# A change to a kernel

A Trainium2 kernel in Tile. Each change is traced through the code before it is run; then its result is given, and at the end why.

## The reference

~~~python
import numpy as np
import jax
import jax.numpy as jnp
def _softmax(x, axis=-1):
    return jax.nn.softmax(x, axis=axis)
def _gelu(x):
    return jax.nn.gelu(x, approximate=True)
def _silu(x):
    return jax.nn.silu(x)
def _sigmoid(x):
    return jax.nn.sigmoid(x)
def _layernorm(x, axis=-1, eps=1e-05):
    m = jnp.mean(x, axis=axis, keepdims=True)
    v = jnp.var(x, axis=axis, keepdims=True)
    return (x - m) / jnp.sqrt(v + eps)
def _scatter_add(tgt, idx, src, axis=0):
    return tgt.at[idx].add(src)
def _segment_sum(src, seg, n):
    return jax.ops.segment_sum(src, seg, n)
kernel_name = 'mk_macaron_d1_jaxref_r4_c5503c'
def setup_inputs(seed: int=0):
    np.random.seed(seed)
    _w = jnp.asarray
    def _L0_attn_setup():
        import jax, jax.numpy as jnp
        import numpy as np
        from jax import lax
        BLOCK_LEN = 128
        NEG_INF = -1000000000.0
        key = jax.random.key(seed)
        ks = jax.random.split(key, 8)
        N, L, Dm = (2, 2048, 1024)
        W, H, dh = (256, 16, 64)
        s = lambda fan: 1.0 / np.sqrt(fan)
        return {'inputs': jax.random.normal(ks[0], (N, L, Dm), jnp.float32), 'conv_w': jax.random.normal(ks[1], (3, Dm, 3 * W), jnp.float32) * s(3 * Dm), 'conv_b': jnp.zeros((3 * W,), jnp.float32), 'wq': jax.random.normal(ks[2], (W, H, dh), jnp.float32) * s(W), 'bq': jnp.zeros((H, dh), jnp.float32), 'wk': jax.random.normal(ks[3], (W, H, dh), jnp.float32) * s(W), 'bk': jnp.zeros((H, dh), jnp.float32), 'wv': jax.random.normal(ks[4], (W, H, dh), jnp.float32) * s(W), 'bv': jnp.zeros((H, dh), jnp.float32), 'wo': jax.random.normal(ks[5], (H, dh, W), jnp.float32) * s(H * dh), 'bo': jnp.zeros((W,), jnp.float32), 'proj_w': jax.random.normal(ks[6], (W, Dm), jnp.float32) * s(W), 'proj_b': jnp.zeros((Dm,), jnp.float32)}
    _L0_attn_in = _L0_attn_setup()
    def _L0_ffn_setup():
        import jax, jax.numpy as jnp
        import numpy as np
        @jax.custom_vjp
        def ste_sign(w):
            return jnp.sign(w)
        def _ste_fwd(w):
            return (jnp.sign(w), w)
        def _ste_bwd(w, g):
            mask = ((w > -1) & (w < 1)).astype(g.dtype)
            return (g * mask,)
        ste_sign.defvjp(_ste_fwd, _ste_bwd)
        key = jax.random.key(seed)
        k = jax.random.split(key, 6)
        B, S, H, O, E = (4, 512, 1024, 1024, 8)
        return {'x': jax.random.normal(k[0], (B, S, H), dtype=jnp.float32), 'weight': jax.random.normal(k[1], (O, H), dtype=jnp.float32) * 0.02, 'bias': jax.random.normal(k[2], (O,), dtype=jnp.float32) * 0.02, 'gate_w': jax.random.normal(k[3], (E, H), dtype=jnp.float32) * 0.02, 'in_channel_scale': jax.random.normal(k[4], (E, H), dtype=jnp.float32), 'out_channel_scale': jax.random.normal(k[5], (E, O), dtype=jnp.float32)}
    _L0_ffn_in = _L0_ffn_setup()
    _d = {'L0_attn_inputs': _L0_attn_in['inputs'], 'L0_attn_conv_w': _L0_attn_in['conv_w'], 'L0_attn_conv_b': _L0_attn_in['conv_b'], 'L0_attn_wq': _L0_attn_in['wq'], 'L0_attn_bq': _L0_attn_in['bq'], 'L0_attn_wk': _L0_attn_in['wk'], 'L0_attn_bk': _L0_attn_in['bk'], 'L0_attn_wv': _L0_attn_in['wv'], 'L0_attn_bv': _L0_attn_in['bv'], 'L0_attn_wo': _L0_attn_in['wo'], 'L0_attn_bo': _L0_attn_in['bo'], 'L0_attn_proj_w': _L0_attn_in['proj_w'], 'L0_attn_proj_b': _L0_attn_in['proj_b'], 'L0_ffn_weight': _L0_ffn_in['weight'], 'L0_ffn_bias': _L0_ffn_in['bias'], 'L0_ffn_gate_w': _L0_ffn_in['gate_w'], 'L0_ffn_in_channel_scale': _L0_ffn_in['in_channel_scale'], 'L0_ffn_out_channel_scale': _L0_ffn_in['out_channel_scale']}
    _x0 = _d['L0_attn_inputs']
    _d['L0_attn_inputs'] = jax.random.normal(jax.random.fold_in(jax.random.key(seed), 1), (1, 2048, 1024), dtype=_x0.dtype)
    del _x0
    return _d
def reference(L0_attn_inputs, L0_attn_conv_w, L0_attn_conv_b, L0_attn_wq, L0_attn_bq, L0_attn_wk, L0_attn_bk, L0_attn_wv, L0_attn_bv, L0_attn_wo, L0_attn_bo, L0_attn_proj_w, L0_attn_proj_b, L0_ffn_weight, L0_ffn_bias, L0_ffn_gate_w, L0_ffn_in_channel_scale, L0_ffn_out_channel_scale):
    def _L0_attn_ref(inputs, conv_w, conv_b, wq, bq, wk, bk, wv, bv, wo, bo, proj_w, proj_b):
        import jax, jax.numpy as jnp
        import numpy as np
        from jax import lax
        BLOCK_LEN = 128
        NEG_INF = -1000000000.0
        N, L, Dm = inputs.shape
        x = lax.conv_general_dilated(inputs, conv_w, window_strides=(1,), padding='SAME', dimension_numbers=('NWC', 'WIO', 'NWC')) + conv_b
        q, k, v = jnp.split(x, 3, axis=-1)
        W_ = q.shape[-1]
        nb = L // BLOCK_LEN
        q = q.reshape(N * nb, BLOCK_LEN, W_)
        k = k.reshape(N * nb, BLOCK_LEN, W_)
        v = v.reshape(N * nb, BLOCK_LEN, W_)
        dh = wq.shape[-1]
        qh = jnp.einsum('btd,dhe->bthe', q, wq) + bq
        kh = jnp.einsum('btd,dhe->bthe', k, wk) + bk
        vh = jnp.einsum('btd,dhe->bthe', v, wv) + bv
        scale = 1.0 / jnp.sqrt(jnp.asarray(dh, qh.dtype))
        scores = jnp.einsum('bqhe,bkhe->bhqk', qh * scale, kh)
        causal = jnp.tril(jnp.ones((BLOCK_LEN, BLOCK_LEN), bool))
        scores = jnp.where(causal, scores, NEG_INF)
        p = jax.nn.softmax(scores, axis=-1)
        o = jnp.einsum('bhqk,bkhe->bqhe', p, vh)
        o = jnp.einsum('bqhe,hed->bqd', o, wo) + bo
        o = o.reshape(N, L, W_)
        return o @ proj_w + proj_b
    def _L0_ffn_ref(x, weight, bias, gate_w, in_channel_scale, out_channel_scale):
        import jax, jax.numpy as jnp
        import numpy as np
        @jax.custom_vjp
        def ste_sign(w):
            return jnp.sign(w)
        def _ste_fwd(w):
            return (jnp.sign(w), w)
        def _ste_bwd(w, g):
            mask = ((w > -1) & (w < 1)).astype(g.dtype)
            return (g * mask,)
        ste_sign.defvjp(_ste_fwd, _ste_bwd)
        B, S, H = x.shape
        xf = x.reshape(-1, H)
        router_logits = xf @ gate_w.T
        routing = jax.nn.softmax(router_logits.astype(jnp.float32), axis=1).astype(x.dtype)
        in_scale = routing @ in_channel_scale
        out_scale = routing @ out_channel_scale
        wb = ste_sign(weight)
        out = xf * in_scale @ wb.T * out_scale + bias
        return out.reshape(B, S, -1)
    x = L0_attn_inputs
    x = x + 0.5 * _L0_ffn_ref(_layernorm(x, axis=-1), L0_ffn_weight, L0_ffn_bias, L0_ffn_gate_w, L0_ffn_in_channel_scale, L0_ffn_out_channel_scale)
    x = x + _L0_attn_ref(_layernorm(x, axis=-1), L0_attn_conv_w, L0_attn_conv_b, L0_attn_wq, L0_attn_bq, L0_attn_wk, L0_attn_bk, L0_attn_wv, L0_attn_bv, L0_attn_wo, L0_attn_bo, L0_attn_proj_w, L0_attn_proj_b)
    x = x + 0.5 * _L0_ffn_ref(_layernorm(x, axis=-1), L0_ffn_weight, L0_ffn_bias, L0_ffn_gate_w, L0_ffn_in_channel_scale, L0_ffn_out_channel_scale)
    return x
_drawn_inputs = setup_inputs
def setup_inputs(seed=0):
    import zlib
    import numpy as np
    out = dict(_drawn_inputs(seed))
    spreads = {'L0_attn_conv_b': (0.0, 0.1),
     'L0_attn_bq': (0.0, 0.8),
     'L0_attn_bk': (0.0, 0.8),
     'L0_attn_bv': (0.0, 0.1),
     'L0_attn_bo': (0.0, 0.1),
     'L0_attn_proj_b': (0.0, 0.1)}
    factors = {'L0_ffn_bias': 8.0}
    for name, (base, spread) in spreads.items():
        noise = np.random.default_rng([zlib.crc32(name.encode()), seed]).standard_normal(out[name].shape)
        drawn = base * np.exp(spread * noise) if base else spread * noise
        out[name] = jnp.asarray(drawn.astype(out[name].dtype))
    for name, factor in factors.items():
        out[name] = (out[name] * factor).astype(out[name].dtype)
    return out
~~~

## The kernel

This version passes the check below.

~~~python
from contextlib import ExitStack
import concourse.bass as bass
import concourse.tile as tile
from concourse import mybir
from concourse.bass import ds, ts
from concourse.masks import make_identity
from concourse._compat import with_exitstack
F32 = mybir.dt.float32
F32R = mybir.dt.float32r
DRAM = bass.MemoryType.DRAM
AF = mybir.ActivationFunctionType
ALU = mybir.AluOpType
AX = mybir.AxisListType
PSUM = bass.MemoryType.PSUM
P = 128
NB = 512
EPS = 1e-5
NEG_INF = -1.0e9
@with_exitstack
def kernel_body(
    ctx: ExitStack,
    tc: tile.TileContext,
    x: bass.AP,
    conv_w: bass.AP,
    conv_b: bass.AP,
    wq: bass.AP,
    bq: bass.AP,
    wk: bass.AP,
    bk: bass.AP,
    wv: bass.AP,
    bv: bass.AP,
    wo: bass.AP,
    bo: bass.AP,
    proj_w: bass.AP,
    proj_b: bass.AP,
    weight_t: bass.AP,
    bias: bass.AP,
    gate_t: bass.AP,
    ics: bass.AP,
    ocs: bass.AP,
    out: bass.AP,
):
    nc = tc.nc
    T, D = x.shape
    E = ics.shape[0]
    W, HE = wq.shape
    DH = 64
    NT = T // P
    DC = D // P
    NW = conv_w.shape[0]
    WC = W // P
    NHP = HE // P
    NG = T // NB
    BPG = NB // P
    NH2 = D // NB
    QC = 32
    QSCALE = 1.0 / (DH**0.5)
    def pool(stack, name, bufs, **kw):
        return stack.enter_context(tc.tile_pool(name=name, bufs=bufs, reuse_waits="tile", **kw))
    const = pool(ctx, "const", 1)
    spill = pool(ctx, "spill", 1, space=DRAM)
    small = pool(ctx, "small", 4)
    banks = {n: pool(ctx, f"ps_{n}", 2, space=PSUM) for n in ("mm", "acc", "tr", "sm")}
    def bank(kind, shape, name):
        return banks[kind].tile(shape, F32, name=name, tag=kind)
    fw = pool(ctx, "fw", 1)
    sw = fw.tile([P, DC, D], F32R, name="sw")
    tables = fw.tile([P, NB], F32R, name="tables")
    assert NH2 == 2 and 16 * E == P
    hbias = fw.tile([P, D], F32, name="hbias")
    b1 = ctx.enter_context(ExitStack())
    cwp = pool(b1, "cwp", 6)
    up = pool(b1, "up", 1)
    vp05 = pool(b1, "vp05", 1)
    tf = b1.enter_context(ExitStack())
    xlp = pool(tf, "xlp", 2, side="right")
    vsp = pool(tf, "vsp", 1, side="right")
    ring = b1.enter_context(ExitStack())
    xring = pool(ring, "xring", 7, side="right")
    xwp = pool(ring, "xwp", 3, side="right")
    xnp = pool(ring, "xnp", 2, side="right")
    x1 = {}
    def load_x(t):
        x1[t] = xring.tile([P, D], F32, name=f"x1_{t}", tag="x1")
        nc.sync.dma_start(out=x1[t], in_=x[ts(t, P), :])
    def pin(ins):
        tc.keep_in_program_order(ins)
    ident = const.tile([P, P], F32, name="ident")
    make_identity(nc, ident)
    nhalf = const.tile([P, 1], F32, name="nhalf")
    nc.gpsimd.memset(nhalf, -0.5)
    gate_sb = const.tile([P, DC, QC], F32, name="gate_sb")
    nc.gpsimd.memset(gate_sb, 0.0)
    halves = const.tile([1, P], F32, name="halves")
    nc.gpsimd.memset(halves, 0.5)
    fold = const.tile([P, E], F32, name="fold")
    lower = const.tile([P, 1], F32, name="lower")
    sides = const.tile([P, 1], F32, name="sides")
    def small_constants():
        nc.vector.tensor_copy(fold, ident[:, 0:E])
        for j in range(1, 4):
            nc.vector.tensor_tensor(fold, fold, ident[:, ds(j * QC, E)], ALU.add)
        half = ident.rearrange("p (g h j) -> p g h j", g=4, h=2)[:, :, 1, :]
        nc.vector.tensor_reduce(lower, half, AX.XY, ALU.add)
        nc.vector.tensor_scalar(sides, lower, -2.0, 1.0, ALU.mult, ALU.add)
    def table_loads(tmp):
        raw = tmp[:, 0, 0:NB]
        for n, src in enumerate((ics, ocs)):
            for h in range(NH2):
                nc.gpsimd.dma_start(
                    out=raw[ts(2 * n + h, QC), :],
                    in_=src[:, ts(h, NB)].unsqueeze(0).broadcast_to([4, E, NB]),
                )
        return raw
    def table_terms(raw, upper):
        nc.vector.tensor_scalar(raw, raw, lower, None, ALU.mult)
        nc.vector.scalar_tensor_tensor(tables, upper.bitcast(F32), sides, raw, ALU.mult, ALU.add)
    conv_b_sb = const.tile([P, NW], F32, name="conv_b_sb")
    bq_sb = const.tile([P, NHP], F32, name="bq_sb")
    bk_sb = const.tile([P, NHP], F32, name="bk_sb")
    bv_sb = const.tile([P, NHP], F32, name="bv_sb")
    bo_sb = const.tile([P, WC], F32, name="bo_sb")
    def normalize(dst, src, name, pinned=False, on_vector=False):
        stats = small.tile([P, NH2, 6], F32, name=f"st_{name}", tag="stats")
        for h in range(NH2):
            ins = nc.vector.bn_stats(out=stats[:, h, :], in_=src[:, ts(h, NB)])
            if pinned:
                pin(ins)
        mv = small.tile([P, 2], F32, name=f"mv_{name}", tag="mv")
        nc.vector.bn_aggr(out=mv, in_=stats)
        rstd = small.tile([P, 1], F32, name=f"rs_{name}", tag="rstd")
        nc.vector.tensor_scalar(rstd, mv[:, 1:2], EPS, None, ALU.add)
        nc.gpsimd.tensor_tensor(rstd, rstd, nhalf, ALU.pow)
        if on_vector:
            nc.vector.tensor_scalar(dst, src, mv[:, 0:1], rstd, ALU.subtract, ALU.mult)
            return
        shift = small.tile([P, 1], F32, name=f"sh_{name}", tag="shift")
        nc.gpsimd.tensor_scalar(shift, mv[:, 0:1], rstd, -1.0, ALU.mult, ALU.mult)
        nc.scalar.activation(dst, src, AF.Identity, bias=shift, scale=rstd)
    class Ffn:
        def __init__(self, name, work, xnp, first, end, row, ahead, after, beside):
            self.name, self.work, self.xnp, self.first, self.end = name, work, xnp, first, end
            self.row, self.ahead, self.after, self.beside = row, ahead, after, beside
            self.xns, self.xnTs, self.lgps, self.routs, self.rTs, self.oscs, self.ys = ({} for _ in range(7))
        def norm(self, t, pinned=False, on_vector=False):
            for n in range(t, min(t + 2, self.end)):
                self.ahead(n)
            self.xns[t] = self.xnp.tile([P, D], F32, name=f"xn_{self.name}_{t}", tag="xn")
            normalize(self.xns[t], self.row(t), f"{self.name}_{t}", pinned, on_vector)
        def add_bias(self, t):
            nc.gpsimd.dma_start(out=self.row(t), in_=hbias, accum_op=ALU.add)
        def transpose(self, t, copy=nc.scalar.copy):
            xn = self.xns.pop(t)
            xnT = self.work.tile([P, DC, P], F32, name=f"xnT_{self.name}_{t}", tag="xnT", bufs=3)
            for h in range(DC // 4):
                tr = bank("tr", [P, 4, P], f"tr_{self.name}_{t}_{h}")
                for c in range(4):
                    nc.tensor.transpose(tr[:, c, :], xn[:, ts(4 * h + c, P)], ident)
                copy(xnT[:, 4 * h : 4 * h + 4, :], tr)
            self.xnTs[t] = xnT
        def gate(self, t):
            xnT = self.xnTs[t]
            lgp = bank("sm", [P, P], f"lgp_{self.name}_{t}")
            for c in range(DC):
                nc.tensor.matmul(
                    lgp[ts(c % 4, QC), :],
                    lhsT=gate_sb[:, c, :],
                    rhs=xnT[:, c, :],
                    start=(c < 4),
                    stop=(c >= DC - 4),
                )
            lgs = small.tile([P, P], F32, name=f"lgs_{self.name}_{t}", tag="lgs", bufs=2)
            nc.scalar.copy(lgs, lgp)
            self.lgps[t] = lgs
        def route(self, t):
            lg = bank("sm", [P, E], f"lg_{self.name}_{t}")
            nc.tensor.matmul(lg, lhsT=self.lgps.pop(t), rhs=fold, start=True, stop=True)
            nmax = small.tile([P, 1], F32, name=f"nm_{self.name}_{t}", tag="nmax")
            nc.vector.tensor_reduce(nmax, lg, AX.X, ALU.max, negate=True)
            rout = small.tile([P, E], F32, name=f"ro_{self.name}_{t}", tag="rout")
            rsum = small.tile([P, 1], F32, name=f"rsum_{self.name}_{t}", tag="rsum")
            nc.scalar.activation(rout, lg, AF.Exp, bias=nmax, accum_out=rsum)
            nc.vector.reciprocal(rsum, rsum)
            rhl = small.tile([P, 8, 2, E], F32R, name=f"rhl_{self.name}_{t}", tag="rhl")
            copies = rout.unsqueeze(1).broadcast_to([P, 8, E])
            nc.vector.tensor_scalar(rhl[:, :, 0, :], copies, rsum, None, ALU.mult)
            nc.vector.scalar_tensor_tensor(
                rhl[:, :, 1, :], copies, rsum, rhl[:, :, 0, :].bitcast(F32), ALU.mult, ALU.subtract
            )
            self.routs[t] = rhl
        def turn(self, t):
            rt = bank("sm", [P, P], f"rt_{self.name}_{t}")
            nc.tensor.transpose(rt, self.routs.pop(t).bitcast(F32).rearrange("p a b e -> p (a b e)"), ident)
            rT = small.tile([P, P], F32R, name=f"rT_{self.name}_{t}", tag="rT", bufs=2)
            nc.vector.tensor_copy(rT, rt)
            self.rTs[t] = rT
        def scale(self, t, copy=nc.scalar.copy):
            xnT, rT = self.xnTs.pop(t), self.rTs[t]
            yhl = self.work.tile([P, 2, DC, P], F32R, name=f"y_{self.name}_{t}", tag="y")
            scs = [bank("tr", [P, 4, P], f"is_{self.name}_{t}_{h}") for h in range(NH2)]
            for c in range(4):
                for h, sc in enumerate(scs):
                    nc.tensor.matmul(
                        sc[:, c, :],
                        lhsT=tables[ts(h, QC), ts(c, P)],
                        rhs=rT[ts(h, QC), :],
                        start=True,
                        stop=True,
                    )
            for h, sc in enumerate(scs):
                y = xnT[:, 4 * h : 4 * h + 4, :]
                nc.vector.tensor_tensor(y, y, sc, ALU.mult)
                yh, yl = (yhl[:, n, 4 * h : 4 * h + 4, :] for n in range(2))
                copy(yh, y)
                nc.gpsimd.tensor_tensor(yl, y, yh.bitcast(F32), ALU.subtract)
            self.ys[t] = yhl
        def out_scale(self, t):
            rT = self.rTs.pop(t)
            osc = self.work.tile([P, D], F32, name=f"os_{self.name}_{t}", tag="osc")
            pos = [bank("acc", [P, NB], f"po_{self.name}_{t}_{h}") for h in range(NH2)]
            for h, po in enumerate(pos):
                rows = ts(NH2 + h, QC)
                nc.tensor.matmul(po, lhsT=rT[rows, :], rhs=tables[rows, :], start=True, stop=True)
            for h, po in enumerate(pos):
                nc.scalar.mul(osc[:, ts(h, NB)], po, 0.5)
            self.oscs[t] = osc
        def main(self, t, *halves, between=None):
            y, osc, xrow = self.ys[t], self.oscs[t], self.row(t)
            pms = {h: bank("mm", [P, NB], f"pm_{self.name}_{t}_{h}") for h in halves}
            for c in range(DC):
                if between and c == DC - 2:
                    between()
                for h, pm in pms.items():
                    for n in range(2):
                        nc.tensor.matmul(
                            pm,
                            lhsT=y[:, n, c, :],
                            rhs=sw[:, c, ts(h, NB)],
                            start=(c == 0 and n == 0),
                            stop=(c == DC - 1 and n == 1),
                        )
            for h, pm in pms.items():
                o, xt = osc[:, ts(h, NB)], xrow[:, ts(h, NB)]
                nc.vector.tensor_tensor(pm, pm, o, ALU.mult)
                nc.vector.tensor_tensor(xt, xt, pm, ALU.add)
            if NH2 - 1 in pms:
                del self.ys[t], self.oscs[t]
        def fill(self):
            a = self.first
            return [
                lambda: (self.norm(a), self.add_bias(a), self.norm(a + 1, True), self.add_bias(a + 1)),
                lambda: self.on(self.transpose, a),
                lambda: self.on(self.gate, a),
                lambda: (self.on(self.route, a), self.on(self.transpose, a + 1)),
                lambda: (self.on(self.turn, a), self.on(self.gate, a + 1)),
                lambda: (self.on(self.scale, a), self.on(self.out_scale, a)),
                lambda: (self.on(self.route, a + 1), self.norm(a + 2, True), self.add_bias(a + 2)),
                lambda: (self.on(self.transpose, a + 2), self.on(self.turn, a + 1)),
                lambda: (self.on(self.gate, a + 2), self.norm(a + 3, True), self.add_bias(a + 3)),
            ]
        def on(self, stage, t, *more):
            if self.first <= t < self.end:
                stage(t, *more)
        def run(self):
            for t in range(self.first, self.end):
                self.on(self.norm, t + 4, t == self.first)
                self.on(self.add_bias, t + 4)
                if t + 1 not in self.ys:
                    self.on(self.scale, t + 1)
                self.on(self.route, t + 2)
                begun = t not in self.ys
                if not begun:
                    self.main(t, 0)
                self.on(self.transpose, t + 3)
                self.on(self.out_scale, t + 1)
                if not begun:
                    self.main(t, 1)
                self.on(self.turn, t + 2)
                self.on(self.gate, t + 3)
                self.on(self.after, t - 1)
                self.beside(t)
    NK = 6
    SCALES = (1.0 / 4, -1.0 / 6, -1.0 / 6, 1.0 / 24, 1.0 / 24, 1.0)
    HALVES = 2
    TH = T // HALVES
    NQ = TH // 4
    QT = P // 4
    TPH = NT // HALVES
    ROW = QT + 1
    LEFT, RIGHT = 3 * ROW - 1, QT
    win_dram = [spill.tile([P, DC, 4 * ROW], F32, name=f"win_{t}") for t in range(NT)]
    v_dram = [spill.tile([P, NK, TPH, DC * QT], F32, name=f"v_{half}") for half in range(HALVES)]
    x2, xws, xls, V = {}, {}, {}, {}
    def next_x(t):
        if t not in x1:
            load_x(t)
    def window(t):
        if t not in xws:
            xws[t] = xwp.tile([P, DC, 4 * ROW], F32, name=f"xw_{t}", tag="xw")
            nc.gpsimd.memset(xws[t][:, :, 2 * ROW - 1 :: 2 * ROW], 0.0)
            if t == 0:
                nc.gpsimd.memset(xws[t][:, :, LEFT : LEFT + 1], 0.0)
            if t == NT - 1:
                nc.gpsimd.memset(xws[t][:, :, RIGHT : RIGHT + 1], 0.0)
        return xws[t]
    def norm_transpose(t):
        xn = xnp.tile([P, D], F32, name=f"x2n_{t}", tag="xn")
        x2[t] = spill.tile([P, D], F32, name=f"x2_{t}")
        nc.sync.dma_start(out=x2[t], in_=x1[t])
        normalize(xn, x1.pop(t), f"x2_{t}")
        xw = window(t)
        for h in range(DC // 4):
            tr = bank("acc", [P, 4, P], f"tr2_{t}_{h}")
            for c in range(4):
                nc.tensor.transpose(tr[:, c, :], xn[:, ts(4 * h + c, P)], ident)
            rows4 = xw[:, 4 * h : 4 * h + 4, :].rearrange("p c (k q) -> p c k q", q=ROW)
            nc.scalar.copy(rows4[:, :, :, 0:QT], tr.rearrange("p c (q k) -> p c k q", k=4))
        if t > 0:
            nc.gpsimd.tensor_copy(xws[t - 1][:, :, RIGHT : RIGHT + 1], xw[:, :, 0:1])
            nc.sync.dma_start(out=win_dram[t - 1], in_=xws.pop(t - 1))
        if t + 1 < NT:
            nc.gpsimd.tensor_copy(window(t + 1)[:, :, LEFT : LEFT + 1], xw[:, :, LEFT + QT : LEFT + ROW])
        else:
            nc.sync.dma_start(out=win_dram[t], in_=xws.pop(t))
    def load_window(t):
        xls[t] = xlp.tile([P, DC, 4 * ROW], F32, name=f"xl_{t}", tag="xl")
        nc.sync.dma_start(out=xls[t], in_=win_dram[t])
    def transform(n):
        t, second = divmod(n, 2)
        if not second:
            vs = vsp.tile([P, NK, DC, QT], F32, name=f"vs_{t}", tag="vs")
            xls[t] = xls[t], vs
        xl, vs = xls[t]
        d = [xl[:, :, ds(at, QT)] for at in (LEFT, 0, ROW, 2 * ROW, LEFT + 1, 1)]
        v = [vs[:, k, :, :] for k in range(NK)]
        tmp = vsp.tile([P, DC, QT], F32, name=f"vt_{n}", tag="vt")
        if not second:
            nc.vector.scalar_tensor_tensor(v[1], d[2], -4.0, d[4], ALU.mult, ALU.add)
            nc.vector.scalar_tensor_tensor(tmp, d[1], -4.0, d[3], ALU.mult, ALU.add)
            nc.vector.tensor_tensor(v[2], v[1], tmp, ALU.subtract)
            nc.vector.tensor_tensor(v[1], v[1], tmp, ALU.add)
            nc.vector.tensor_tensor(v[3], d[4], d[2], ALU.subtract)
            nc.vector.tensor_tensor(v[0], d[0], d[2], ALU.subtract)
        else:
            nc.vector.scalar_tensor_tensor(v[0], v[0], 4.0, v[3], ALU.mult, ALU.add)
            nc.vector.tensor_tensor(tmp, d[3], d[1], ALU.subtract)
            nc.vector.scalar_tensor_tensor(v[4], tmp, -2.0, v[3], ALU.mult, ALU.add)
            nc.vector.scalar_tensor_tensor(v[3], tmp, 2.0, v[3], ALU.mult, ALU.add)
            nc.vector.tensor_tensor(v[5], d[5], d[3], ALU.subtract)
            nc.vector.scalar_tensor_tensor(v[5], tmp, -4.0, v[5], ALU.mult, ALU.add)
            nc.sync.dma_start(
                out=v_dram[t // TPH][:, :, t % TPH, :], in_=vs.rearrange("p k c q -> p k (c q)")
            )
    def beside(t):
        for n in range(2 * TPH):
            if t == 4 + n * 11 // (2 * TPH):
                transform(n)
        for n in range(TPH):
            if t + 1 == 4 + 2 * n * 11 // (2 * TPH):
                load_window(n)
        if t == NT - 3:
            load_g(0, 0)
            load_g(0, 1)
        if t == NT - 2:
            load_v(0, vp05, (0, 5))
    def load_v(half, vp, ks):
        for k in ks:
            V[half, k] = vp.tile([P, TPH, DC, QT], F32, name=f"v_{half}_{k}", tag=f"v{k}")
            nc.sync.dma_start(out=V[half, k].rearrange("p t c q -> p t (c q)"), in_=v_dram[half][:, k])
    gs, us = {}, {}
    def load_g(half, w):
        for j in range(3):
            gs[half, w, j] = cwp.tile([P, DC, P], F32, name=f"g_{half}_{w}_{j}", tag="cw")
            nc.sync.dma_start(out=gs[half, w, j], in_=conv_w[w, :, j])
    qkv_dram = [[spill.tile([P, TH], F32, name=f"qkv_{half}_{w}") for w in range(NW)] for half in range(HALVES)]
    def taps(half, w, ks):
        g = [gs[half, w, j] for j in range(3)]
        u = us.setdefault((half, w), {})
        for k in ks:
            u[k] = up.tile([P, DC, P], F32, name=f"u_{half}_{w}_{k}", tag=f"u{k}")
        su = up.tile([P, DC, P], F32, name=f"su_{half}_{w}_{ks[0]}", tag="su")
        if ks[0] == 1:
            pin(nc.vector.tensor_tensor(su, g[0], g[2], ALU.add))
            nc.vector.tensor_tensor(u[1], su, g[1], ALU.add)
            nc.vector.tensor_tensor(u[2], su, g[1], ALU.subtract)
        else:
            nc.vector.scalar_tensor_tensor(su, g[2], 4.0, g[0], ALU.mult, ALU.add)
            nc.vector.scalar_tensor_tensor(u[3], g[1], 2.0, su, ALU.mult, ALU.add)
            nc.vector.scalar_tensor_tensor(u[4], g[1], -2.0, su, ALU.mult, ALU.add)
    PAIRS = ((0, 5), (1, 2), (3, 4))
    def conv(half, mp):
        order = [(w, i) for w in range(NW) for i in range(len(PAIRS))]
        if half == 0:
            order.insert(1, order.pop(len(PAIRS)))
        ms = {}
        for at, (w, i) in enumerate(order):
            m = ms.setdefault(w, {})
            acc = bank("mm" if at % 2 == 0 else "acc", [P, 2, NQ], f"cv_{half}_{w}_{i}")
            for n, k in enumerate(PAIRS[i]):
                uk = gs[half, w, 0 if k == 0 else 2] if i == 0 else us[half, w][k]
                for c in range(DC):
                    nc.tensor.matmul(
                        acc[:, n, :].rearrange("p (t q) -> p t q", q=QT),
                        lhsT=uk[:, c, :],
                        rhs=V[half, k][:, :, c, :],
                        start=(c == 0),
                        stop=(c == DC - 1),
                    )
            for n, k in enumerate(PAIRS[i]):
                m[k] = mp.tile([P, NQ], F32, name=f"m_{half}_{w}_{k}", tag=f"m{k}", bufs=2 if i == 0 else 1)
                if k == 1:
                    nc.scalar.activation(
                        m[k], acc[:, n, :], AF.Identity, bias=conv_b_sb[:, w : w + 1], scale=SCALES[k]
                    )
                else:
                    nc.scalar.mul(m[k], acc[:, n, :], SCALES[k])
            if i == len(PAIRS) - 1:
                if half + 1 < HALVES or w + 2 < NW:
                    load_g(half + (w + 2) // NW, (w + 2) % NW)
                ahead = divmod(half * NW + w + 1, NW)
                if ahead[0] < HALVES:
                    taps(*ahead, (1, 2))
                y = mp.tile([P, NQ, 4], F32, name=f"y4_{half}_{w}", tag="y4")
                pp, rr = (mp.tile([P, NQ], F32, name=f"c_{half}_{w}_{n}", tag=f"c{n}", bufs=1) for n in range(2))
                qq, ss = m[2], m[4]
                nc.vector.tensor_tensor(pp, m[1], m[2], ALU.add)
                nc.vector.tensor_tensor(qq, m[1], m[2], ALU.subtract)
                nc.vector.tensor_tensor(rr, m[3], m[4], ALU.add)
                nc.vector.tensor_tensor(ss, m[3], m[4], ALU.subtract)
                nc.vector.tensor_tensor(m[0], m[0], pp, ALU.add)
                nc.vector.tensor_tensor(y[:, :, 0], m[0], rr, ALU.add)
                nc.vector.scalar_tensor_tensor(y[:, :, 1], ss, 2.0, qq, ALU.mult, ALU.add)
                nc.vector.scalar_tensor_tensor(y[:, :, 2], rr, 4.0, pp, ALU.mult, ALU.add)
                nc.vector.tensor_tensor(m[5], m[5], qq, ALU.add)
                nc.vector.scalar_tensor_tensor(y[:, :, 3], ss, 8.0, m[5], ALU.mult, ALU.add)
                nc.sync.dma_start(out=qkv_dram[half][w], in_=y.rearrange("p q j -> p (q j)"))
                if ahead[0] < HALVES:
                    taps(*ahead, (3, 4))
            if half == 0 and at < 2 * TPH:
                transform(2 * TPH + at)
                if at % 2 == 0 and at + 2 < 2 * TPH:
                    load_window(TPH + at // 2 + 1)
    def begin(ffn, work):
        raws = {}
        def load_raw(c):
            raws[c] = cwp.tile([P, D], F32, name=f"raw_{c}", tag="cw")
            nc.sync.dma_start(out=raws[c], in_=weight_t[ts(c, P), :])
        def sign(*chunks):
            for c in chunks:
                nc.scalar.activation(sw[:, c, :], raws[c], AF.Sign)
        tmp = work.tile([P, 2, D], F32, name="tables_raw", tag="y")
        upper = work.tile([P, 2, D], F32R, name="tables_upper", tag="y")[:, 0, 0:NB]
        rows = work.tile([P, D], F32, name="gate_rows", tag="osc")[0:DC, :]
        brow = work.tile([P, D], F32, name="bias_row", tag="osc")[0:1, :]
        nc.scalar.dma_start(out=rows, in_=gate_t.rearrange("(c p) e -> c (p e)", p=P))
        nc.scalar.dma_start(out=brow, in_=bias)
        load_x(0)
        load_x(1)
        for c in range(6):
            load_raw(c)
        load_x(2)
        raw = table_loads(tmp)
        small_constants()
        gt = bank("sm", [P, E, DC], "gt")
        for e in range(E):
            nc.tensor.transpose(gt[:, e, :], rows.rearrange("c (p e) -> c e p", e=E)[:, e, :], ident[0:DC, 0:DC])
        nc.scalar.copy(gate_sb[:, :, 0:E], gt.rearrange("p e c -> p c e"))
        ffn.norm(0)
        ffn.norm(1, on_vector=True)
        ffn.transpose(0)
        ffn.transpose(1, nc.vector.tensor_copy)
        for h in range(NH2):
            hb = bank("acc", [P, NB], f"hb_{h}")
            nc.tensor.matmul(hb, lhsT=halves, rhs=brow[:, ts(h, NB)], start=True, stop=True)
            nc.vector.tensor_copy(hbias[:, ts(h, NB)], hb)
        ffn.add_bias(0)
        ffn.add_bias(1)
        ffn.gate(0)
        nc.scalar.copy(upper, raw)
        ffn.route(0)
        table_terms(raw, upper)
        ffn.gate(1)
        sign(0)
        load_raw(6)
        ffn.turn(0)
        ffn.route(1)
        sign(1)
        load_raw(7)
        load_x(3)
        ffn.scale(0)
        ffn.turn(1)
        sign(2, 3)
        ffn.scale(1, nc.vector.tensor_copy)
        sign(4, 5)
        ffn.norm(2, on_vector=True)
        ffn.add_bias(2)
        sign(6)
        ffn.out_scale(0)
        sign(7)
        def third():
            ffn.transpose(2, nc.vector.tensor_copy)
            ffn.norm(3, on_vector=True)
            ffn.add_bias(3)
        ffn.main(0, 0, 1, between=third)
        ffn.gate(2)
    with ExitStack() as ph:
        work = pool(ph, "work1", 2, side="right")
        ffn = Ffn("f1", work, xnp, 0, NT, lambda t: x1[t], next_x, norm_transpose, beside)
        with tc.manual_schedule():
            begin(ffn, work)
        for dst, src in ((conv_b_sb, conv_b), (bq_sb, bq), (bk_sb, bk), (bv_sb, bv), (bo_sb, bo)):
            tc.keep_in_program_order(nc.gpsimd.dma_start(out=dst, in_=src))
        ffn.run()
    vp14 = pool(b1, "vp14", 1)
    load_v(0, vp14, (1, 2, 3, 4))
    taps(0, 0, (1, 2))
    norm_transpose(NT - 1)
    load_window(TPH)
    taps(0, 0, (3, 4))
    ring.close()
    mp = pool(b1, "mp", 2)
    conv(0, mp)
    tf.close()
    load_v(1, vp05, (0, 5))
    load_v(1, vp14, (1, 2, 3, 4))
    b2 = ctx.enter_context(ExitStack())
    aw = pool(b2, "aw", 1, side="right")
    qkvp = pool(b2, "qkvp", 2, side="right")
    qkvs = {}
    def load_qkv(g):
        qkvs[g] = qkvp.tile([P, NW, NB], F32, name=f"qkv_{g}", tag="qkv")
        half, at = divmod(g * NB, TH)
        for w in range(NW):
            nc.sync.dma_start(out=qkvs[g][:, w, :], in_=qkv_dram[half][w][:, ds(at, NB)])
    def load_rows(pl, w_dram, name, n):
        w_sb = pl.tile([P, w_dram.shape[0] // P, n], F32, name=name)
        pin(nc.sync.dma_start(out=w_sb, in_=w_dram.rearrange("(c p) n -> p c n", p=P)))
        return w_sb
    load_qkv(0)
    wv_sb, wq_sb, wk_sb = (load_rows(aw, a, n, HE) for a, n in ((wv, "wv_sb"), (wq, "wq_sb"), (wk, "wk_sb")))
    conv(1, mp)
    b1.close()
    b3 = ctx.enter_context(ExitStack())
    f2 = ctx.enter_context(ExitStack())
    rring = pool(b3, "rring", 8)
    rows, x3 = {}, {}
    def load_rows2(t):
        if t in rows:
            return
        rows[t] = rring.tile([P, D], F32, name=f"xf_{t}", tag="x")
        nc.sync.dma_start(out=rows[t], in_=x3[t])
    def store(t):
        nc.sync.dma_start(out=out[ts(t, P), :], in_=rows.pop(t))
    with ExitStack() as ph:
        ow = pool(ph, "ow", 1)
        ap2 = pool(ph, "ap2", 2)
        ap4 = pool(ph, "ap4", 4)
        load_qkv(1)
        wo_sb, pw_sb = load_rows(ow, wo, "wo_sb", W), load_rows(ow, proj_w, "pw_sb", D)
        projb_sb = ow.tile([P, D], F32, name="projb_sb")
        nc.sync.dma_start(out=projb_sb, in_=proj_b.broadcast_to([P, D]))
        PPV = NB // P
        steps = [(g, hp) for g in range(NG) for hp in range(NHP)]
        vhs, qks, prs, pTs, oTs, accs = {}, {}, {}, {}, {}, {}
        def stage_qkv(g, hp):
            if hp == 0 and g > 0 and g + 1 < NG:
                load_qkv(g + 1)
            if hp == 1:
                for t in range(g * BPG, (g + 1) * BPG):
                    rows[t] = rring.tile([P, D], F32, name=f"xr_{t}", tag="x")
                    nc.sync.dma_start(out=rows[t], in_=x2[t])
            if 3 <= hp < 3 + BPG:
                xt = rows[g * BPG + hp - 3]
                pin(nc.gpsimd.tensor_tensor(xt, xt, projb_sb, ALU.add))
            if hp % PPV == 0:
                half = hp // PPV
                vh = ap2.tile([P, BPG, NB], F32, name=f"vh_{g}_{half}", tag="vh")
                for b in range(BPG):
                    pv = bank("mm", [P, NB], f"pv_{g}_{half}_{b}")
                    for c in range(WC):
                        nc.tensor.matmul(
                            pv,
                            lhsT=qkvs[g][:, 2 * WC + c, ts(b, P)],
                            rhs=wv_sb[:, c, ts(half, NB)],
                            start=(c == 0),
                            stop=(c == WC - 1),
                        )
                    if b % 2 == 0:
                        nc.scalar.copy(vh[:, b, :], pv)
                    else:
                        nc.vector.tensor_copy(vh[:, b, :], pv)
                vhs[g, half] = vh
            got = []
            for n, (w_sb, first) in enumerate(((wq_sb, 0), (wk_sb, WC))):
                pq = bank("mm", [P, NB], f"pq_{g}_{hp}_{n}")
                for c in range(WC):
                    nc.tensor.matmul(
                        pq,
                        lhsT=w_sb[:, c, ts(hp, P)],
                        rhs=qkvs[g][:, first + c, :],
                        start=(c == 0),
                        stop=(c == WC - 1),
                    )
                h = ap2.tile([P, NB], F32, name=f"qk_{g}_{hp}_{n}", tag=f"qk{n}")
                if n == 0:
                    nc.vector.tensor_scalar(h, pq, bq_sb[:, hp : hp + 1], QSCALE, ALU.add, ALU.mult)
                else:
                    nc.vector.tensor_scalar(h, pq, bk_sb[:, hp : hp + 1], None, ALU.add)
                got.append(h)
            qks[g, hp] = got
        def stage_softmax(g, hp):
            qh, kh = qks.pop((g, hp))
            sc = [bank("tr", [P, BPG, P], f"sc_{g}_{hp}_{j}") for j in range(2)]
            for b in range(BPG):
                for j in range(2):
                    nc.tensor.matmul(
                        sc[j][:, b, :],
                        lhsT=qh[ts(j, DH), ts(b, P)],
                        rhs=kh[ts(j, DH), ts(b, P)],
                        start=True,
                        stop=True,
                    )
            prs[g, hp] = []
            for j in range(2):
                p = ap4.tile([P, BPG, P], F32, name=f"p_{g}_{hp}_{j}", tag="p")
                nc.scalar.copy(p, sc[j])
                nc.gpsimd.affine_select(
                    out=p,
                    in_=p,
                    pattern=[[0, BPG], [-1, P]],
                    compare_op=ALU.is_ge,
                    fill=NEG_INF,
                    base=0,
                    channel_multiplier=1,
                )
                nmax = small.tile([P, BPG], F32, name=f"anm_{g}_{hp}_{j}", tag="anmax")
                nc.vector.tensor_reduce(nmax, p, AX.X, ALU.max, negate=True)
                asum = small.tile([P, BPG], F32, name=f"asum_{g}_{hp}_{j}", tag="asum")
                for b in range(BPG):
                    nc.scalar.activation(
                        p[:, b, :],
                        p[:, b, :],
                        AF.Exp,
                        bias=nmax[:, b : b + 1],
                        accum_out=asum[:, b : b + 1],
                    )
                nc.vector.reciprocal(asum, asum)
                nc.vector.tensor_tensor(p, p, asum.unsqueeze(2).broadcast_to([P, BPG, P]), ALU.mult)
                prs[g, hp].append(p)
        def stage_transpose(g, hp):
            pTs[g, hp] = []
            for j, p in enumerate(prs.pop((g, hp))):
                pt = bank("sm", [P, BPG, P], f"pt_{g}_{hp}_{j}")
                for b in range(BPG):
                    nc.tensor.transpose(pt[:, b, :], p[:, b, :], ident)
                pT = ap4.tile([P, BPG, P], F32, name=f"pT_{g}_{hp}_{j}", tag="pT")
                if j == 0:
                    nc.scalar.copy(pT, pt)
                else:
                    nc.vector.tensor_copy(pT, pt)
                pTs[g, hp].append(pT)
        def stage_values(g, hp):
            pT, vh = pTs.pop((g, hp)), vhs[g, hp // PPV]
            po = bank("sm", [P, BPG, P], f"ao_{g}_{hp}")
            for b in range(BPG):
                for j in range(2):
                    nc.tensor.matmul(
                        po[ts(j, DH), b, :],
                        lhsT=vh[:, b, ds((hp % PPV) * P + j * DH, DH)],
                        rhs=pT[j][:, b, :],
                        start=True,
                        stop=True,
                    )
            oT = ap2.tile([P, BPG, P], F32, name=f"oT_{g}_{hp}", tag="oT")
            nc.vector.tensor_scalar(oT, po, bv_sb[:, hp : hp + 1], None, ALU.add)
            oTs[g, hp] = oT
        def stage_wo(g, hp):
            oT = oTs.pop((g, hp)).rearrange("p b q -> p (b q)")
            if hp == 0:
                accs[g] = [bank("acc", [P, NB], f"acc_{g}_{m}") for m in range(WC)]
            for m in range(WC):
                nc.tensor.matmul(
                    accs[g][m],
                    lhsT=wo_sb[:, hp, ts(m, P)],
                    rhs=oT,
                    start=(hp == 0),
                    stop=(hp == NHP - 1),
                )
            if hp == NHP - 1:
                o2T = ap2.tile([P, WC, NB], F32, name=f"o2T_{g}", tag="o2T", bufs=1)
                for m in range(WC):
                    nc.scalar.activation(o2T[:, m, :], accs[g][m], AF.Identity, bias=bo_sb[:, m : m + 1])
                accs[g] = o2T
        def stage_proj(g):
            o2T = accs.pop(g)
            for b in range(BPG):
                for h in range(NH2):
                    pp = bank("mm", [P, NB], f"pp_{g}_{b}_{h}")
                    for m in range(WC):
                        nc.tensor.matmul(
                            pp,
                            lhsT=o2T[:, m, ts(b, P)],
                            rhs=pw_sb[:, m, ts(h, NB)],
                            start=(m == 0),
                            stop=(m == WC - 1),
                        )
                    xt = rows[g * BPG + b][:, ts(h, NB)]
                    nc.vector.tensor_tensor(xt, pp, xt, ALU.add)
                t = g * BPG + b
                x3[t] = spill.tile([P, D], F32, name=f"x3_{t}")
                nc.sync.dma_start(out=x3[t], in_=rows.pop(t))
        stages = (stage_qkv, stage_softmax, stage_transpose, stage_values, stage_wo)
        ended, parts = None, []
        for i in range(len(steps) + len(stages)):
            for n, stage in enumerate(stages):
                if 0 <= i - n < len(steps):
                    stage(*steps[i - n])
                if n == 0 and i == len(steps) - 1:
                    b2.close()
                    work = pool(f2, "work2", 2, side="right")
                    ffn = Ffn("f2", work, work, 0, NT, lambda t: rows[t], load_rows2, store, lambda t: None)
                    parts = ffn.fill()
                if n == 1 and ended is not None:
                    stage_proj(ended)
                    ended = None
                if n in (1, 3) and i >= len(steps) and parts:
                    parts.pop(0)()
            last = i - (len(stages) - 1)
            if 0 <= last < len(steps) and steps[last][1] == NHP - 1:
                ended = steps[last][0]
    for part in parts:
        part()
    ffn.run()
    store(NT - 1)
    f2.close()
    b3.close()
def kernel(**inputs):
    import numpy as _np
    import concourse.bacc as _bacc
    import concourse.tile as _tile
    from concourse import mybir as _mybir
    from concourse.bass_utils import run_bass_kernel_spmd as _run
    i = {
        n.replace("L0_attn_", "").replace("L0_ffn_", ""): _np.asarray(v) for n, v in inputs.items()
    }
    def columns(b):
        return b.reshape(-1, P).T
    d, w3 = i["conv_w"].shape[1:]
    w = i["wq"].shape[0]
    laid = {
        "x": i["inputs"].reshape(-1, d),
        "conv_w": i["conv_w"].reshape(3, d // P, P, w3 // P, P).transpose(3, 2, 0, 1, 4),
        "conv_b": columns(i["conv_b"]),
        "wq": i["wq"].reshape(w, -1),
        "bq": columns(i["bq"]),
        "wk": i["wk"].reshape(w, -1),
        "bk": columns(i["bk"]),
        "wv": i["wv"].reshape(w, -1),
        "bv": columns(i["bv"]),
        "wo": i["wo"].reshape(-1, w),
        "bo": columns(i["bo"]),
        "proj_w": i["proj_w"],
        "proj_b": i["proj_b"].reshape(1, d),
        "weight_t": i["weight"].T,
        "bias": i["bias"].reshape(1, d),
        "gate_t": i["gate_w"].T,
        "ics": i["in_channel_scale"],
        "ocs": i["out_channel_scale"],
    }
    nc = _bacc.Bacc("TRN2", target_bir_lowering=False, num_devices=1)
    arrays, args = {}, []
    for name, a in laid.items():
        a = _np.ascontiguousarray(a)
        arrays[f"in_{name}_dram"] = a
        args.append(
            nc.dram_tensor(f"in_{name}_dram", a.shape, _mybir.dt.from_np(a.dtype), kind="ExternalInput").ap()
        )
    args.append(nc.dram_tensor("out_0_dram", laid["x"].shape, _mybir.dt.float32, kind="ExternalOutput").ap())
    with _tile.TileContext(nc) as tc:
        kernel_body(tc, *args)
    r = _run(nc, [arrays], core_ids=[0])
    return r.results[0]["out_0_dram"].reshape(i["inputs"].shape)
~~~

## The check

Each version is built for the chip and then run in the instruction-level simulator with its race detector on. The run must end, and the outputs must be finite and agree with the reference within bounds. A version can fail by a data race, a semaphore race, a deadlock, NaN or inf, wrong values, a read of memory that it has not written, or a refusal by the build. The simulator fills memory that was never written with NaN and refuses most reads of bytes that still belong to an earlier tile. Tile gives a tile its slot at its first write; tiles of one tag take their slots in the order in which the code first writes them, while other ready work may be reordered; a deadlock over slots is found when the kernel is built.

## Change 1, to the kernel above

~~~diff
--- before.py
+++ after.py
@@ -138,9 +138,9 @@
         nc.gpsimd.tensor_scalar(shift, mv[:, 0:1], rstd, -1.0, ALU.mult, ALU.mult)
         nc.scalar.activation(dst, src, AF.Identity, bias=shift, scale=rstd)
     class Ffn:
-        def __init__(self, name, work, xnp, first, end, row, ahead, after, beside):
+        def __init__(self, name, work, xnp, first, end, row, ahead, after, between, beside):
             self.name, self.work, self.xnp, self.first, self.end = name, work, xnp, first, end
-            self.row, self.ahead, self.after, self.beside = row, ahead, after, beside
+            self.row, self.ahead, self.after, self.between, self.beside = row, ahead, after, between, beside
             self.xns, self.xnTs, self.lgps, self.routs, self.rTs, self.oscs, self.ys = ({} for _ in range(7))
         def norm(self, t, pinned=False, on_vector=False):
             for n in range(t, min(t + 2, self.end)):
@@ -194,7 +194,7 @@
             rT = small.tile([P, P], F32R, name=f"rT_{self.name}_{t}", tag="rT", bufs=2)
             nc.vector.tensor_copy(rT, rt)
             self.rTs[t] = rT
-        def scale(self, t, copy=nc.scalar.copy):
+        def scale(self, t, copy=nc.scalar.copy, out=False):
             xnT, rT = self.xnTs.pop(t), self.rTs[t]
             yhl = self.work.tile([P, 2, DC, P], F32R, name=f"y_{self.name}_{t}", tag="y")
             scs = [bank("tr", [P, 4, P], f"is_{self.name}_{t}_{h}") for h in range(NH2)]
@@ -207,6 +207,8 @@
                         start=True,
                         stop=True,
                     )
+            if out:
+                self.out_scale(t)
             for h, sc in enumerate(scs):
                 y = xnT[:, 4 * h : 4 * h + 4, :]
                 nc.vector.tensor_tensor(y, y, sc, ALU.mult)
@@ -224,11 +226,11 @@
             for h, po in enumerate(pos):
                 nc.scalar.mul(osc[:, ts(h, NB)], po, 0.5)
             self.oscs[t] = osc
-        def main(self, t, *halves, between=None):
+        def main(self, t, *halves, between=None, at=DC - 2):
             y, osc, xrow = self.ys[t], self.oscs[t], self.row(t)
             pms = {h: bank("mm", [P, NB], f"pm_{self.name}_{t}_{h}") for h in halves}
             for c in range(DC):
-                if between and c == DC - 2:
+                if between and c == at:
                     between()
                 for h, pm in pms.items():
                     for n in range(2):
@@ -253,30 +255,34 @@
                 lambda: self.on(self.gate, a),
                 lambda: (self.on(self.route, a), self.on(self.transpose, a + 1)),
                 lambda: (self.on(self.turn, a), self.on(self.gate, a + 1)),
-                lambda: (self.on(self.scale, a), self.on(self.out_scale, a)),
+                lambda: self.scale(a, out=True),
                 lambda: (self.on(self.route, a + 1), self.norm(a + 2, True), self.add_bias(a + 2)),
                 lambda: (self.on(self.transpose, a + 2), self.on(self.turn, a + 1)),
-                lambda: (self.on(self.gate, a + 2), self.norm(a + 3, True), self.add_bias(a + 3)),
+                lambda: (self.norm(a + 3, True), self.add_bias(a + 3)),
             ]
         def on(self, stage, t, *more):
             if self.first <= t < self.end:
                 stage(t, *more)
         def run(self):
             for t in range(self.first, self.end):
+                self.on(self.gate, t + 2)
+                if t + 1 in self.ys:
+                    self.out_scale(t + 1)
+                elif t + 1 < self.end:
+                    self.scale(t + 1, out=True)
+                route = lambda: self.on(self.route, t + 2)
+                begun = t not in self.ys
+                if begun:
+                    route()
+                else:
+                    self.main(t, 0, between=route, at=DC // 2)
+                self.on(self.transpose, t + 3)
+                self.on(self.between, t - 2)
+                self.on(self.turn, t + 2)
                 self.on(self.norm, t + 4, t == self.first)
                 self.on(self.add_bias, t + 4)
-                if t + 1 not in self.ys:
-                    self.on(self.scale, t + 1)
-                self.on(self.route, t + 2)
-                begun = t not in self.ys
-                if not begun:
-                    self.main(t, 0)
-                self.on(self.transpose, t + 3)
-                self.on(self.out_scale, t + 1)
                 if not begun:
                     self.main(t, 1)
-                self.on(self.turn, t + 2)
-                self.on(self.gate, t + 3)
                 self.on(self.after, t - 1)
                 self.beside(t)
     NK = 6
@@ -290,7 +296,7 @@
     LEFT, RIGHT = 3 * ROW - 1, QT
     win_dram = [spill.tile([P, DC, 4 * ROW], F32, name=f"win_{t}") for t in range(NT)]
     v_dram = [spill.tile([P, NK, TPH, DC * QT], F32, name=f"v_{half}") for half in range(HALVES)]
-    x2, xws, xls, V = {}, {}, {}, {}
+    x2, x2ns, xws, xls, V = {}, {}, {}, {}, {}
     def next_x(t):
         if t not in x1:
             load_x(t)
@@ -303,12 +309,13 @@
             if t == NT - 1:
                 nc.gpsimd.memset(xws[t][:, :, RIGHT : RIGHT + 1], 0.0)
         return xws[t]
-    def norm_transpose(t):
-        xn = xnp.tile([P, D], F32, name=f"x2n_{t}", tag="xn")
+    def norm_x2(t):
+        xn = x2ns[t] = xnp.tile([P, D], F32, name=f"x2n_{t}", tag="xn")
         x2[t] = spill.tile([P, D], F32, name=f"x2_{t}")
         nc.sync.dma_start(out=x2[t], in_=x1[t])
         normalize(xn, x1.pop(t), f"x2_{t}")
-        xw = window(t)
+    def transpose_x2(t):
+        xn, xw = x2ns.pop(t), window(t)
         for h in range(DC // 4):
             tr = bank("acc", [P, 4, P], f"tr2_{t}_{h}")
             for c in range(4):
@@ -353,10 +360,10 @@
             )
     def beside(t):
         for n in range(2 * TPH):
-            if t == 4 + n * 11 // (2 * TPH):
+            if t == 5 + n * 11 // (2 * TPH):
                 transform(n)
         for n in range(TPH):
-            if t + 1 == 4 + 2 * n * 11 // (2 * TPH):
+            if t == 4 + 2 * n * 11 // (2 * TPH):
                 load_window(n)
         if t == NT - 3:
             load_g(0, 0)
@@ -502,10 +509,9 @@
             ffn.norm(3, on_vector=True)
             ffn.add_bias(3)
         ffn.main(0, 0, 1, between=third)
-        ffn.gate(2)
     with ExitStack() as ph:
         work = pool(ph, "work1", 2, side="right")
-        ffn = Ffn("f1", work, xnp, 0, NT, lambda t: x1[t], next_x, norm_transpose, beside)
+        ffn = Ffn("f1", work, xnp, 0, NT, lambda t: x1[t], next_x, norm_x2, transpose_x2, beside)
         with tc.manual_schedule():
             begin(ffn, work)
         for dst, src in ((conv_b_sb, conv_b), (bq_sb, bq), (bk_sb, bk), (bv_sb, bv), (bo_sb, bo)):
@@ -514,7 +520,9 @@
     vp14 = pool(b1, "vp14", 1)
     load_v(0, vp14, (1, 2, 3, 4))
     taps(0, 0, (1, 2))
-    norm_transpose(NT - 1)
+    norm_x2(NT - 1)
+    transpose_x2(NT - 2)
+    transpose_x2(NT - 1)
     load_window(TPH)
     taps(0, 0, (3, 4))
     ring.close()
@@ -718,7 +726,7 @@
                 if n == 0 and i == len(steps) - 1:
                     b2.close()
                     work = pool(f2, "work2", 2, side="right")
-                    ffn = Ffn("f2", work, work, 0, NT, lambda t: rows[t], load_rows2, store, lambda t: None)
+                    ffn = Ffn("f2", work, work, 0, NT, lambda t: rows[t], load_rows2, store, lambda t: None, lambda t: None)
                     parts = ffn.fill()
                 if n == 1 and ended is not None:
                     stage_proj(ended)
~~~

### Trace

1. Hunks in order.
- `Ffn.__init__`: takes a new callback `between`.
- `scale`: new flag `out`, which calls `out_scale(t)` after the `tr`-bank matmuls and before the `y` work. Touches `acc` banks, tag `osc`, `rTs`.
- `main`: new argument `at`, the trip at which the local `between` runs.
- `fill`: the fifth part is `scale(a, out=True)`; the last no longer gates `a + 2`.
- `run`: reordered. `gate(t + 2)` comes first, `route` goes inside `main(t, 0)`, `between(t - 2)` follows `transpose(t + 3)`, and `norm(t + 4)` comes late.
- `norm_transpose` is split into `norm_x2` and `transpose_x2`, with new dict `x2ns`; tags `xn`, `xw`, `acc` banks.
- `beside`: the `transform` trips start at 5 instead of 4, and `load_window` at 4 instead of 3. Touches `xl`, `vs`, `v_dram`.
- `begin`: drops `ffn.gate(2)`.
- The construction of `f1`, the tail after `ffn.run()` and the construction of `f2` follow the new names.

2. Constructor. `f1` passes `norm_x2, transpose_x2, beside` as `after, between, beside`; `f2` passes `store` and two lambdas that take one argument. The argument counts match. Inside `main` the name `between` is the parameter and not the attribute, so `begin`'s `between=third` still runs at `DC - 2` = 6.

3. `scale(out=True)`. Does `out_scale` pop `rTs[t]` before `scale` needs it? The local `rT` is taken first and its matmuls are already issued. The `po` matmuls write `acc` banks and the `is` matmuls write `tr` banks, so no accumulation is shared. For `f1`, `begin` calls `scale(0)`, `scale(1)` and `out_scale(0)`. At t = 0 the branch `if t + 1 in self.ys` therefore calls only `out_scale(1)`. At t = 1, tile 2 takes the `elif`. At t = 15, 16 is neither in `ys` nor below `end`. Each tile gets exactly one `osc`.

4. Gates and routes. For `f1` at t = 0, `gate(2)` needs `xnTs[2]`, which `third` made. `begun` is true because `main(0, 0, 1)` deleted `ys[0]`, so `route()` runs directly. Then `transpose(3)` pops `xns[3]`, `turn(2)` follows, and `norm(4)` comes after. At t = 7: `gate(9)`, `scale(8)`, `main(7, 0)` with `route(9)` at c = 4, `transpose(10)`, `turn(9)`, `norm(11)`, `main(7, 1)`. The lambda reads `t` in the same trip. `route` writes an `sm` bank while `pm` is open in an `mm` bank. The PSUM page of the Trainium skill confines the effect of a `first_mm` to the bank it writes, so the open sum survives.

5. `fill` for `f2`. After the parts, `ys` holds 0, `rTs` holds 1, `xnTs` holds 1 and 2, and `xns` holds 3. At t = 0, `gate(2)` then `scale(1, out=True)` find their inputs, and `main(0, 0)` has `ys[0]` and `oscs[0]`. Nothing is missing.

6. Slots. Tag `xn` in `xnp` has 2 buffers. At the end of trip t the live tiles are `xn[t+4]` and `x2n[t-1]`. In trip t + 1, `transpose(t + 4)` and `transpose_x2(t - 1)` read both before `norm(t + 5)` and `norm_x2(t)` write. Tail: `x2n[14]` and `x2n[15]`, two again. Tag `x1` has 7: rows t - 1 to t + 5 in trip t, seven. `xnT` holds t + 1 to t + 3, three of 3. `y` and `osc` hold t and t + 1, two of 2. `rT[t+1]` is read before `turn(t + 2)` writes. No cyclic wait over slots appears.

7. Windows. `transpose_x2(t)` runs in trip t + 2, after `norm_x2(t)` in trip t + 1. `win_dram[n]` is written by `transpose_x2(n + 1)` in trip n + 3. `load_window(n)` runs at 4 + 22n // 16: trips 4, 5, 6, 8, 9, 10, 12, 13 for n = 0 to 7. The writers run in trips 3 to 10, so each window is written first. `load_window(8)` follows `transpose_x2(14)` and `transpose_x2(15)`; `win_dram[8]` was written in trip 11. `xw` still holds t - 1, t, t + 1 in 3 slots.

8. Transforms. `transform(n)` runs at 5 + n * 11 // 16. n = 0: trip 5, after `load_window(0)` in trip 4. n = 7: 5 + 77 // 16 = 9, after `load_window(3)` in trip 8. n = 14: 5 + 154 // 16 = 14. n = 15: 5 + 165 // 16 = 15. The last transform has thus moved from trip 14 to trip 15.

9. Does anything read `v_dram[0]` before trip 15? `beside` still ends with `if t == NT - 2: load_v(0, vp05, (0, 5))`, and NT - 2 = 14. `load_v` issues `in_=v_dram[half][:, k]`, which covers all `TPH` = 8 tile positions of k = 0 and k = 5. Position 7 is written only by `out=v_dram[t // TPH][:, :, t % TPH, :]` in `transform(15)`, whose `divmod(15, 2)` gives tile 7, second part. That DMA is now traced one trip after the load. Before the change n = 15 fell at 4 + 10 = 14, and the transform loop stands above the load in `beside`, so the order held.

10. Can the order be restored elsewhere? Tile derives dependencies from the traced order: the load in trip 14 comes first, so the later write becomes a write after a read and is held behind the load. That removes a race and fixes the wrong order. `v_0` is its own named tile in the `spill` pool and nothing else writes position 7. `load_v(0, vp14, (1, 2, 3, 4))` is traced after `run()` and sees complete data; only k = 0 and k = 5 are affected.

11. What do the bytes hold? They were never written, so the simulator has NaN there. The DMA reads them as the source of `V[0, 0][:, 7]` and `V[0, 5][:, 7]`. `conv(0, mp)` uses these as `rhs` for pair (0, 5), then `m[0]` and `m[5]` enter `y4`, `qkv_dram`, attention and the output.

12. Forecast. The reordered pipeline and the slots close. The moved schedule in `beside` leaves `load_v` in trip 14 ahead of the last write of `v_dram[0]` in trip 15, on every schedule. The root is a read of unwritten DRAM. Because such memory is filled with NaN and the bytes belong to no earlier tile, it is expected to show as NaN on the way; a report as an unwritten read is the close second.

Verdict before the run: it produces NaN or inf (chance of passing: 3 in 100).

### Result

The version produced NaN or inf.

~~~text
NonfiniteError: v_0_140 has 32768 nan elements, 12.5%
~~~

## Trying a fix

Step 9 found it. The message's 12.5% is one of eight tile positions, and its 32768 elements are 128 x 256: position 7 of one k in `v_dram[0]`. `load_v` must be traced after `transform(15)`; trip `NT - 1` supplies that and keeps the later transforms.

~~~diff
--- before.py
+++ after.py
@@ -369,5 +369,5 @@
             load_g(0, 0)
             load_g(0, 1)
-        if t == NT - 2:
+        if t == NT - 1:
             load_v(0, vp05, (0, 5))
     def load_v(half, vp, ks):
~~~

In trip 15 `transform(15)` stands above the load in `beside`, so the load becomes a read after all eight writes of `v_dram[0]`. The tiles of `vp05` have no earlier user and `conv` still follows, so no slot or space total changes. The window loads each precede their transforms, and two `xl` slots suffice. What remains is a fault in the reordered second `Ffn` that the NaN hid, which looks unlikely. Chance of passing: 91 in 100.

The patched version passed the check.

The run confirms that loading in trip 15, below the transform loop, ends the NaN, and the reordered gates, routes and windows pass with it; none was tested alone, and the patched version was not run on a chip. The patch cures the fault. It gives up one trip of lead for the k = 0 and k = 5 loads. Putting the start of `transform` back to trip 4 should also serve (not run), since its last trip in `beside` would then be 14; `load_window` would have to move back one trip with it, because `transform(0)` would otherwise stand above `load_window(0)` in trip 4.

## Why change 1 failed

The rule is that a load must be traced after every write whose data it needs: Tile takes dependencies from the traced order, so a later write waits behind the load instead of feeding it. It comes from the code's program order; the checker's NaN fill only makes the breach visible. Before the change both fell in trip 14, and the transform loop above the load in `beside` protected it.

A chip would be harmed too: the load would read whatever DRAM held there (not run).

The trace in hindsight. The forecast was right. Step 9 decided it, with the trips of step 8 and the order argument of step 10.

One side claim is false. Step 1 calls `scale(a, out=True)` the fifth part of `fill`; it is the sixth, after the part that turns `a` and gates `a + 1`. It is harmless.

The result settles the doubt left in step 12, NaN against an unwritten-read report. The patched version, which keeps the reordered pipeline, supports steps 3 to 7 under the check. Step 10's dependency rule rests on how Tile tracks traced accesses.

To carry over. When a producer's trip formula is shifted inside a pipelined loop, recompute its last trip and compare it with the fixed trip of every consumer of that DRAM buffer, including their order within one trip.
